# Second-block attention pipeline: output transpose moved to another PSUM bank, projection and residual stages run one step later, waits rearranged

A Trainium2 kernel in raw Bass, reviewed for correctness before it was run.

## The reference

~~~python
import numpy as np
import jax
import jax.numpy as jnp
def _softmax(x, axis=-1):
    return jax.nn.softmax(x, axis=axis)
def _gelu(x):
    return jax.nn.gelu(x, approximate=True)
def _silu(x):
    return jax.nn.silu(x)
def _sigmoid(x):
    return jax.nn.sigmoid(x)
def _layernorm(x, axis=-1, eps=1e-05):
    m = jnp.mean(x, axis=axis, keepdims=True)
    v = jnp.var(x, axis=axis, keepdims=True)
    return (x - m) / jnp.sqrt(v + eps)
def _scatter_add(tgt, idx, src, axis=0):
    return tgt.at[idx].add(src)
def _segment_sum(src, seg, n):
    return jax.ops.segment_sum(src, seg, n)
kernel_name = 'mk_cond_seq_d2_seqx_r8_a44a9b'
def setup_inputs(seed: int=0):
    np.random.seed(seed)
    _w = jnp.asarray
    def _rec_inputs():
        import jax
        import jax.numpy as jnp
        _rk = jax.random.key(seed)
        x = 7.22e-05 + 1 * jax.random.normal(jax.random.fold_in(_rk, 1), (16, 128, 128), jnp.float32)
        _lenS = 128 - jax.random.randint(jax.random.fold_in(_rk, 7), (16,), 0, max(1, 128 // 4) + 1, jnp.int32)
        _lenS2 = 128 - jax.random.randint(jax.random.fold_in(_rk, 8), (16,), 0, max(1, 128 // 4) + 1, jnp.int32)
        cond_1024 = 0.0061147 + 1.02565 * jax.random.normal(jax.random.fold_in(_rk, 11), (16, 128), jnp.float32)
        _validS = jnp.arange(128)[None, :] < _lenS[:, None]
        _validS2 = jnp.arange(128)[None, :] < _lenS2[:, None]
        _causal = jnp.tril(jnp.ones((128, 128), dtype=bool))
        mask_BxS_bk1 = jnp.broadcast_to(_validS[:, :], (16, 128))
        return (x, cond_1024, mask_BxS_bk1)
    x, cond_1024, mask_BxS_bk1 = _rec_inputs()
    def _L0_cond_setup():
        import jax, jax.numpy as jnp
        import numpy as np
        DIM = 128
        MLP_RATIO = 4
        EPS = 1e-06
        def rmsnorm(x, w):
            return x * jax.lax.rsqrt(jnp.mean(x * x, axis=-1, keepdims=True) + EPS) * w
        def film(x, cond, w, b):
            ss = cond @ w + b
            scale, shift = jnp.split(ss, 2, axis=-1)
            return x * (1.0 + scale[:, None, :]) + shift[:, None, :]
        key = jax.random.key(seed)
        ks = jax.random.split(key, 16)
        B, N, D = (4, 256, DIM)
        H = D * MLP_RATIO
        s = lambda fan_in: 1.0 / np.sqrt(fan_in)
        return {'x': jax.random.normal(ks[0], (B, N, D), jnp.float32), 'cond': jax.random.normal(ks[1], (B, D), jnp.float32), 'norm1_w': jnp.ones((D,), jnp.float32), 'film1_w': jax.random.normal(ks[2], (D, 2 * D), jnp.float32) * s(D), 'film1_b': jnp.zeros((2 * D,), jnp.float32), 'q_w': jax.random.normal(ks[3], (D, D), jnp.float32) * s(D), 'q_b': jnp.zeros((D,), jnp.float32), 'k_w': jax.random.normal(ks[4], (D, D), jnp.float32) * s(D), 'k_b': jnp.zeros((D,), jnp.float32), 'v_w': jax.random.normal(ks[5], (D, D), jnp.float32) * s(D), 'v_b': jnp.zeros((D,), jnp.float32), 'proj_w': jax.random.normal(ks[6], (D, D), jnp.float32) * s(D), 'proj_b': jnp.zeros((D,), jnp.float32), 'norm2_w': jnp.ones((D,), jnp.float32), 'film2_w': jax.random.normal(ks[7], (D, 2 * D), jnp.float32) * s(D), 'film2_b': jnp.zeros((2 * D,), jnp.float32), 'mlp_w1': jax.random.normal(ks[8], (D, H), jnp.float32) * s(D), 'mlp_b1': jnp.zeros((H,), jnp.float32), 'mlp_w2': jax.random.normal(ks[9], (H, D), jnp.float32) * s(H), 'mlp_b2': jnp.zeros((D,), jnp.float32)}
    _L0_cond_all = _L0_cond_setup()
    _L0_cond_in = {k: v for k, v in _L0_cond_all.items() if k in ('norm1_w', 'film1_w', 'film1_b', 'q_w', 'q_b', 'k_w', 'k_b', 'v_w', 'v_b', 'proj_w', 'proj_b', 'norm2_w', 'film2_w', 'film2_b', 'mlp_w1', 'mlp_b1', 'mlp_w2', 'mlp_b2')}
    del _L0_cond_all
    def _L1_cond_setup():
        import jax, jax.numpy as jnp
        import numpy as np
        B, N, C = (8, 128, 128)
        H = 16
        HD = C // H
        MLP = 4 * C
        EPS = 1e-06
        def _layernorm(x):
            mu = jnp.mean(x, axis=-1, keepdims=True)
            var = jnp.mean((x - mu) ** 2, axis=-1, keepdims=True)
            return (x - mu) * jax.lax.rsqrt(var + EPS)
        def _modulate(x, shift, scale):
            return x * (1.0 + scale[:, None, :]) + shift[:, None, :]
        def _attention(x, padding_mask, qkv_w, qkv_b, proj_w, proj_b):
            b, n, cdim = x.shape
            qkv = x @ qkv_w.T + qkv_b
            qkv = qkv.reshape(b, n, 3, H, HD).transpose(2, 0, 3, 1, 4)
            q, k, v = (qkv[0], qkv[1], qkv[2])
            scale = HD ** (-0.5)
            attn = jnp.einsum('bhnd,bhmd->bhnm', q, k) * scale
            mask = padding_mask[:, None, :] & padding_mask[:, :, None]
            attn = jnp.where(mask[:, None, :, :], attn, -1000000000.0)
            attn = jax.nn.softmax(attn, axis=-1)
            out = jnp.einsum('bhnm,bhmd->bhnd', attn, v)
            out = out.transpose(0, 2, 1, 3).reshape(b, n, cdim)
            return out @ proj_w.T + proj_b
        key = jax.random.key(seed)
        ks = jax.random.split(key, 12)
        x = jax.random.normal(ks[0], (B, N, C), dtype=jnp.float32)
        c = jax.random.normal(ks[1], (B, C), dtype=jnp.float32)
        lengths = jax.random.randint(ks[2], (B,), N // 2, N + 1)
        padding_mask = jnp.arange(N)[None, :] < lengths[:, None]
        s = 0.02
        qkv_w = jax.random.normal(ks[3], (3 * C, C), dtype=jnp.float32) * s
        qkv_b = jnp.zeros((3 * C,), dtype=jnp.float32)
        proj_w = jax.random.normal(ks[4], (C, C), dtype=jnp.float32) * s
        proj_b = jnp.zeros((C,), dtype=jnp.float32)
        fc1_w = jax.random.normal(ks[5], (MLP, C), dtype=jnp.float32) * s
        fc1_b = jnp.zeros((MLP,), dtype=jnp.float32)
        fc2_w = jax.random.normal(ks[6], (C, MLP), dtype=jnp.float32) * s
        fc2_b = jnp.zeros((C,), dtype=jnp.float32)
        ada_w = jax.random.normal(ks[7], (6 * C, C), dtype=jnp.float32) * s
        ada_b = jnp.zeros((6 * C,), dtype=jnp.float32)
        return {'x': x, 'c': c, 'padding_mask': padding_mask, 'qkv_w': qkv_w, 'qkv_b': qkv_b, 'proj_w': proj_w, 'proj_b': proj_b, 'fc1_w': fc1_w, 'fc1_b': fc1_b, 'fc2_w': fc2_w, 'fc2_b': fc2_b, 'ada_w': ada_w, 'ada_b': ada_b}
    _L1_cond_all = _L1_cond_setup()
    _L1_cond_in = {k: v for k, v in _L1_cond_all.items() if k in ('qkv_w', 'qkv_b', 'proj_w', 'proj_b', 'fc1_w', 'fc1_b', 'fc2_w', 'fc2_b', 'ada_w', 'ada_b')}
    del _L1_cond_all
    return {'x': x, 'cond_1024': cond_1024, 'mask_BxS_bk1': mask_BxS_bk1, 'L0_cond_norm1_w': _L0_cond_in['norm1_w'], 'L0_cond_film1_w': _L0_cond_in['film1_w'], 'L0_cond_film1_b': _L0_cond_in['film1_b'], 'L0_cond_q_w': _L0_cond_in['q_w'], 'L0_cond_q_b': _L0_cond_in['q_b'], 'L0_cond_k_w': _L0_cond_in['k_w'], 'L0_cond_k_b': _L0_cond_in['k_b'], 'L0_cond_v_w': _L0_cond_in['v_w'], 'L0_cond_v_b': _L0_cond_in['v_b'], 'L0_cond_proj_w': _L0_cond_in['proj_w'], 'L0_cond_proj_b': _L0_cond_in['proj_b'], 'L0_cond_norm2_w': _L0_cond_in['norm2_w'], 'L0_cond_film2_w': _L0_cond_in['film2_w'], 'L0_cond_film2_b': _L0_cond_in['film2_b'], 'L0_cond_mlp_w1': _L0_cond_in['mlp_w1'], 'L0_cond_mlp_b1': _L0_cond_in['mlp_b1'], 'L0_cond_mlp_w2': _L0_cond_in['mlp_w2'], 'L0_cond_mlp_b2': _L0_cond_in['mlp_b2'], 'L1_cond_qkv_w': _L1_cond_in['qkv_w'], 'L1_cond_qkv_b': _L1_cond_in['qkv_b'], 'L1_cond_proj_w': _L1_cond_in['proj_w'], 'L1_cond_proj_b': _L1_cond_in['proj_b'], 'L1_cond_fc1_w': _L1_cond_in['fc1_w'], 'L1_cond_fc1_b': _L1_cond_in['fc1_b'], 'L1_cond_fc2_w': _L1_cond_in['fc2_w'], 'L1_cond_fc2_b': _L1_cond_in['fc2_b'], 'L1_cond_ada_w': _L1_cond_in['ada_w'], 'L1_cond_ada_b': _L1_cond_in['ada_b']}
def reference(x, cond_1024, mask_BxS_bk1, L0_cond_norm1_w, L0_cond_film1_w, L0_cond_film1_b, L0_cond_q_w, L0_cond_q_b, L0_cond_k_w, L0_cond_k_b, L0_cond_v_w, L0_cond_v_b, L0_cond_proj_w, L0_cond_proj_b, L0_cond_norm2_w, L0_cond_film2_w, L0_cond_film2_b, L0_cond_mlp_w1, L0_cond_mlp_b1, L0_cond_mlp_w2, L0_cond_mlp_b2, L1_cond_qkv_w, L1_cond_qkv_b, L1_cond_proj_w, L1_cond_proj_b, L1_cond_fc1_w, L1_cond_fc1_b, L1_cond_fc2_w, L1_cond_fc2_b, L1_cond_ada_w, L1_cond_ada_b):
    import jax
    import jax.numpy as jnp
    def _L0_cond_ref(x, cond, norm1_w, film1_w, film1_b, q_w, q_b, k_w, k_b, v_w, v_b, proj_w, proj_b, norm2_w, film2_w, film2_b, mlp_w1, mlp_b1, mlp_w2, mlp_b2):
        import jax, jax.numpy as jnp
        import numpy as np
        DIM = 128
        MLP_RATIO = 4
        EPS = 1e-06
        def rmsnorm(x, w):
            return x * jax.lax.rsqrt(jnp.mean(x * x, axis=-1, keepdims=True) + EPS) * w
        def film(x, cond, w, b):
            ss = cond @ w + b
            scale, shift = jnp.split(ss, 2, axis=-1)
            return x * (1.0 + scale[:, None, :]) + shift[:, None, :]
        B, N, D = x.shape
        x_in = x
        h = film(rmsnorm(x, norm1_w), cond, film1_w, film1_b)
        Q = h @ q_w + q_b
        K = h @ k_w + k_b
        V = h @ v_w + v_b
        scores = jnp.einsum('bnd,bmd->bnm', Q, K) * D ** (-0.5)
        attn = jax.nn.softmax(scores, axis=-1)
        out = jnp.einsum('bnm,bmd->bnd', attn, V)
        x = x_in + (out @ proj_w + proj_b)
        x_in = x
        h = film(rmsnorm(x, norm2_w), cond, film2_w, film2_b)
        h = jax.nn.gelu(h @ mlp_w1 + mlp_b1, approximate=False) @ mlp_w2 + mlp_b2
        return x_in + h
    def _L1_cond_ref(x, c, padding_mask, qkv_w, qkv_b, proj_w, proj_b, fc1_w, fc1_b, fc2_w, fc2_b, ada_w, ada_b):
        import jax, jax.numpy as jnp
        import numpy as np
        B, N, C = (8, 128, 128)
        H = 16
        HD = C // H
        MLP = 4 * C
        EPS = 1e-06
        def _layernorm(x):
            mu = jnp.mean(x, axis=-1, keepdims=True)
            var = jnp.mean((x - mu) ** 2, axis=-1, keepdims=True)
            return (x - mu) * jax.lax.rsqrt(var + EPS)
        def _modulate(x, shift, scale):
            return x * (1.0 + scale[:, None, :]) + shift[:, None, :]
        def _attention(x, padding_mask, qkv_w, qkv_b, proj_w, proj_b):
            b, n, cdim = x.shape
            qkv = x @ qkv_w.T + qkv_b
            qkv = qkv.reshape(b, n, 3, H, HD).transpose(2, 0, 3, 1, 4)
            q, k, v = (qkv[0], qkv[1], qkv[2])
            scale = HD ** (-0.5)
            attn = jnp.einsum('bhnd,bhmd->bhnm', q, k) * scale
            mask = padding_mask[:, None, :] & padding_mask[:, :, None]
            attn = jnp.where(mask[:, None, :, :], attn, -1000000000.0)
            attn = jax.nn.softmax(attn, axis=-1)
            out = jnp.einsum('bhnm,bhmd->bhnd', attn, v)
            out = out.transpose(0, 2, 1, 3).reshape(b, n, cdim)
            return out @ proj_w.T + proj_b
        mod = jax.nn.silu(c) @ ada_w.T + ada_b
        shift_msa, scale_msa, gate_msa, shift_mlp, scale_mlp, gate_mlp = jnp.split(mod, 6, axis=1)
        h = _modulate(_layernorm(x), shift_msa, scale_msa)
        x = x + gate_msa[:, None, :] * _attention(h, padding_mask, qkv_w, qkv_b, proj_w, proj_b)
        h = _modulate(_layernorm(x), shift_mlp, scale_mlp)
        h = jax.nn.gelu(h @ fc1_w.T + fc1_b, approximate=True) @ fc2_w.T + fc2_b
        x = x + gate_mlp[:, None, :] * h
        return x
    x = _L0_cond_ref(x, cond_1024, L0_cond_norm1_w, L0_cond_film1_w, L0_cond_film1_b, L0_cond_q_w, L0_cond_q_b, L0_cond_k_w, L0_cond_k_b, L0_cond_v_w, L0_cond_v_b, L0_cond_proj_w, L0_cond_proj_b, L0_cond_norm2_w, L0_cond_film2_w, L0_cond_film2_b, L0_cond_mlp_w1, L0_cond_mlp_b1, L0_cond_mlp_w2, L0_cond_mlp_b2)
    x = _L1_cond_ref(x, cond_1024, mask_BxS_bk1, L1_cond_qkv_w, L1_cond_qkv_b, L1_cond_proj_w, L1_cond_proj_b, L1_cond_fc1_w, L1_cond_fc1_b, L1_cond_fc2_w, L1_cond_fc2_b, L1_cond_ada_w, L1_cond_ada_b)
    return x
_drawn_inputs = setup_inputs
def setup_inputs(seed=0):
    import zlib
    import numpy as np
    out = dict(_drawn_inputs(seed))
    spreads = {'L0_cond_norm1_w': (1.0, 0.2),
     'L0_cond_film1_b': (0.0, 0.1),
     'L0_cond_q_b': (0.0, 0.1),
     'L0_cond_k_b': (0.0, 0.8),
     'L0_cond_v_b': (0.0, 0.1),
     'L0_cond_proj_b': (0.0, 0.1),
     'L0_cond_norm2_w': (1.0, 0.2),
     'L0_cond_film2_b': (0.0, 0.1),
     'L0_cond_mlp_b1': (0.0, 0.1),
     'L0_cond_mlp_b2': (0.0, 0.1),
     'L1_cond_qkv_b': (0.0, 0.8),
     'L1_cond_proj_b': (0.0, 0.8),
     'L1_cond_fc1_b': (0.0, 0.8),
     'L1_cond_fc2_b': (0.0, 0.8),
     'L1_cond_ada_b': (0.0, 0.8)}
    factors = {'L1_cond_qkv_w': 8.0,
     'L1_cond_proj_w': 8.0,
     'L1_cond_fc1_w': 8.0,
     'L1_cond_fc2_w': 8.0,
     'L1_cond_ada_w': 5.363}
    for name, (base, spread) in spreads.items():
        noise = np.random.default_rng([zlib.crc32(name.encode()), seed]).standard_normal(out[name].shape)
        drawn = base * np.exp(spread * noise) if base else spread * noise
        out[name] = jnp.asarray(drawn.astype(out[name].dtype))
    for name, factor in factors.items():
        out[name] = (out[name] * factor).astype(out[name].dtype)
    return out
~~~

## The kernel before

This version passed the check below.

Parts that the change does not touch are left out, as marked.

~~~python
from contextlib import ExitStack
import concourse.bass as bass
from concourse import mybir
F32 = mybir.dt.float32
F32R = mybir.dt.float32r
BF16 = mybir.dt.bfloat16
I32 = mybir.dt.int32
ALU = mybir.AluOpType
ACT = mybir.ActivationFunctionType
AX = mybir.AxisListType
B, N, C = 16, 128, 128
H, HD = 16, 8
F = 4 * C
FC = F // C
G = 4
EPS = 1e-6
MASKED = -1e9
MASK_ROW, MAX_ROW = HD, HD + 1
TILE = 32
LEAD = 7
_W = [("cond", B), ("film1", 2 * C), ("film2", 2 * C), ("cols0", 16), ("q", C), ("k", C), ("vt", C),
      ("proj", C), ("x_end", 0), ("mlp1", F), ("mlp2", F), ("m_end", 0), ("ada", 6 * C),
# ... lines 23 to 27 left out
W_ALL = _n
_R = [("proj_b", C), ("mlp_b2", C), ("proj1_b", C), ("fc2_b", C), ("gate_b", 2 * C)]
# ... lines 30 to 33 left out
R_ALL = _n
def build(nc, x, weights, rows, mask, gates, out):
    with ExitStack() as ctx:
        def sb(name, shape, dt=F32):
            return ctx.enter_context(nc.sbuf_tensor(name, shape, dt))
        def sem(name):
            return ctx.enter_context(nc.semaphore(name))
        W = sb("W", [128, W_ALL])
        R = sb("R", [128, R_ALL])
# ... lines 43 to 52 left out
        half = sb("half", [N, B])
        ident = sb("ident", [128, 128])
        xn = [sb(f"xn{u}", [N, G, C]) for u in range(2)]
        hT = [sb(f"hT{u}", [C, G, N]) for u in range(2)]
# ... lines 57 to 82 left out
        aug_rows = nc.dram_tensor("aug_rows", (3, B, N), F32, kind="Internal").ap()
# ... lines 84 to 94 left out
        rden = [sb(f"rden{u}", [N, 16]) for u in range(2)]
        on = [sb(f"on{u}", [N, 16, HD]) for u in range(2)]
        onT = [sb(f"onT{u}", [C, N]) for u in range(2)]
        attn = [sb(f"attn{u}", [N, C]) for u in range(2)]
        gated = [sb(f"gated{u}", [N, C]) for u in range(2)]
        ps = ctx.enter_context(nc.psum_tensor("ps", [128, 8, 512], F32))
# ... lines 101 to 110 left out
        COL = {"q_b": 0, "k_b": 1, "v_b": 2, "n1": 3, "n2": 4, "film1": 5, "film2": 7, "mlp_b1": 9}
        COL1 = {"ada": 0, "v_b": 6, "fc1": 7, "q_b": 11, "k_b": 12}
        names = """x_in0 x_in1 x_in2 x_in3 w_film w_attn0 w_ada w_mlp0 w_block1 rows_in mask_in mask_rin gate_out gate_in y_out
# ... lines 114 to 117 left out
            c_pow c_xb c_gp c_xc c_Tx c_h c_Q c_K c_V c_q c_k c_v c_qs c_ks
            c_S c_max c_NT c_nm c_nms0 c_nms1 c_T c_exp c_PV c_oT c_T2 c_rden c_on c_T3 c_onT c_pr c_at c_ga c_res c_st
            d_pow d_xn d_xb d_T d_h d_M1 d_gelu d_M2 d_gm d_gp d_res""".split()
        s = {n: sem(n) for n in names}
        PER_GROUP = 2 * G + 2
        def stats_end(k, g):
            return PER_GROUP * (G * k + g + 1)
        UP = (2, 3, 0, 1)
        K_BANK = (7, 6, 6, 6)
        V_BANK = (4, 6, 6, 6)
        block = ctx.enter_context(nc.Block())
        @block.sync
        def _(sp):
            sp.dma_start(xs[:, 0:G], x[:, 0:G]).then_inc(s["x_in0"], 16)
            for n, (a, b) in enumerate((("q", "x_end"), ("ada", "q1"), ("mlp1", "m_end"), ("q1", None))):
                a, b = W_AT[a], W_AT[b] if b else W_ALL
                sp.dma_start(W[:, a:b], weights[:, a:b]).then_inc(s[("w_attn0", "w_ada", "w_mlp0", "w_block1")[n]], 16)
                if n == 0:
# ... lines 136 to 165 left out
            for b in range(B):
                shift(b)
                if b + G < B and b % G == 0:
                    spread_q(b // G + 1)
                if b + G < B and b % G == 1:
                    spread_k(b // G + 1)
            for n, (b, size) in enumerate(((0, G), (G, G), (2 * G, G), (3 * G, 2), (3 * G + 2, 2))):
                sp.wait_ge(s["d_res"], n + 1)
                sp.dma_start(out[:, b:b + size], xs[:, b:b + size]).then_inc(s["y_out"], 16)
            sp.wait_ge(s["y_out"], 5 * 16)
        @block.tensor
        def _(pe):
            mm = nc.tensor.matmul
            def transposes(dst, src, signal):
                for j in range(G):
                    ins = nc.tensor.transpose(dst[:, j], src[:, j], ident[:])
                ins.then_inc(signal, 1)
            def a_norm(g):
# ... lines 184 to 224 left out
            def m_down(p, g, w2, o_bank, js=range(G)):
                pe.wait_ge(s[p + "gelu"], FC * (g + 1))
                if p == "b_" and g:
                    pe.wait_ge(s["b_res"], g)
                if p == "d_" and g > 1:
                    pe.wait_ge(s["d_gm"], g - 1)
                for j in js:
                    for f in range(FC):
                        ins = mm(bank(o_bank)[:, j], hid[g % 2][:, f, j], w(w2, C, C * f),
                                 start=(f == 0), stop=(f == FC - 1), skip_group_check=True)
                    if j == G - 1 or (p == "d_" and j == G // 2 - 1):
                        ins.then_inc(s[p + "M2"], 1)
            def turn_x(b):
                pe.wait_ge(s["c_xc"], b + 1)
                nc.tensor.transpose(ps[:, 6, N * (b % G):N * (b % G) + N], xc[b % 4][:], ident[:]).then_inc(s["c_Tx"], 1)
            def project_q(g):
                pe.wait_ge(s["c_h"], G * (g + 1))
                mm(ps[:, 6, :], w("q1"), hc[g % 2][:], start=True, stop=True).then_inc(s["c_Q"], 1)
            def project_k(g):
                mm(ps[:, K_BANK[g], :], w("k1"), hc[g % 2][:], start=True, stop=True).then_inc(s["c_K"], 1)
            def project_v(g):
                for j in range(G):
                    ins = mm(bank(V_BANK[g])[:, j], hc[g % 2][:, j], w("v1"), start=True, stop=True,
                             skip_group_check=True)
                ins.then_inc(s["c_V"], 1)
            def scores(b):
                if b % G == 0:
                    pe.wait_ge(s["c_qs"], 64 * (b // G + 1))
                    pe.wait_ge(s["c_ks"], 64 * (b // G + 1))
                if b:
                    pe.wait_ge(s["c_max"], 2 * b)
                if b > 1:
                    pe.wait_ge(s["c_exp"], 2 * (b - 2) + 1)
                for t in range(4):
                    for r in range(4):
                        some = slice(TILE * r, TILE * r + TILE)
                        ins = mm(bank(r)[:, t], q_pad[some, t, b], k_pad[some, t, b], start=True, stop=True,
                                 skip_group_check=True)
                ins.then_inc(s["c_S"], 1)
            def scores_t(b):
                pe.wait_ge(s["c_nms" + "01"[b % 2]], 16 * (b // 2 + 1))
                if b + 1 < B:
                    pe.wait_ge(s["c_max"], 2 * (b + 1) + 1)
                else:
                    pe.wait_ge(s["c_exp"], 2 * (b - 1) + 1)
                if b == 0:
                    pe.wait_ge(s["b_res"], 4)
                    pe.wait_ge(s["c_v"], 1)
                else:
                    pe.wait_ge(s["c_oT"], b)
                if b > 1:
                    pe.wait_ge(s["c_onT"], b - 1)
                for t in range(4):
                    for r in range(4):
                        some = slice(TILE * r, TILE * r + TILE)
                        ins = mm(bank((0, 1, 4, 5)[r])[:, t], k_pad[some, t, b], q_pad[some, t, b], start=True, stop=True,
                                 skip_group_check=True)
                ins.then_inc(s["c_T"], 1)
            def turn_maxima(b):
                pe.wait_ge(s["c_max"], 2 * b + 2)
                nc.tensor.transpose(ps[0:16, 7, 3 * N:4 * N], nm[b % 2][:], ident[:]).then_inc(s["c_NT"], 1)
            def weighted(b):
                pe.wait_ge(s["c_exp"], 2 * b + 2)
                pe.wait_ge(s["c_v"], b // G + 1)
                v = vx[b // G % 2][:, b % G].rearrange("n (e j s c) -> n e j s c", e=2, j=4, s=2)
                p = pT[b % 2].rearrange("n (e s) j q -> n e j s q", e=2)
                for e in range(2):
                    for s2 in range(2):
                        for j in range(4):
                            ins = mm(ps[32 * j:32 * j + 32, 5, N * e:N * e + N], v[:, e, j, s2], p[:, e, j, s2],
                                     start=(s2 == 0), stop=(s2 == 1), skip_group_check=True)
                ins.then_inc(s["c_PV"], 1)
            def back_a(b):
                pe.wait_ge(s["c_oT"], b + 1)
                if b:
                    pe.wait_ge(s["c_at"], b)
                for e in range(2):
                    ins = nc.tensor.transpose(ps[:, 7, 128 * e:128 * e + 128], oT[b % 2][:, e], ident[:])
                ins.then_inc(s["c_T2"], 1)
            def back_b(b):
                pe.wait_ge(s["c_on"], b + 1)
                pe.wait_ge(s["c_exp"], min(2 * (b + 1) + 2, 2 * B))
                nc.tensor.transpose(ps[:, 4, 0:N], on[b % 2][:].rearrange("n h d -> n (h d)"), ident[:]).then_inc(s["c_T3"], 1)
            def back_c(b):
                pe.wait_ge(s["c_onT"], b + 1)
                pe.wait_ge(s["c_nm"], min(b + 3, B))
                pe.wait_ge(s["c_on"], min(b + 1, B))
                mm(ps[:, 7, 3 * N:3 * N + C], onT[b % 2][:], w("proj1"), start=True, stop=True).then_inc(s["c_pr"], 1)
            def step(b):
                if b < B:
                    scores(b)
                if 0 <= b - 3 < B:
                    back_b(b - 3)
                if 0 <= b - 2 < B:
                    weighted(b - 2)
                if b and b + LEAD < B:
                    if b % G == 1:
                        pe.wait_ge(s["c_q"], b // G + 2)
                    elif b % G == 2:
                        pe.wait_ge(s["c_k"], b // G + 2)
                    elif b % G == 3:
                        pe.wait_ge(s["c_v"], b // G + 2)
                    turn_x(b + LEAD)
                if 0 <= b - 3 < B:
                    back_c(b - 3)
                if b == B:
                    m_up("d_", 0, "fc1", 0, UP, slice(0, 2))
                if 0 <= b - 1 < B:
                    scores_t(b - 1)
                if 0 <= b - 2 < B:
                    back_a(b - 2)
                if b < B:
                    turn_maxima(b)
                if b % G < 3 and b // G + 1 < B // G:
                    g = b // G + 1
                    pe.wait_ge(s["c_h"], min(b + LEAD + 1, B))
                    if b % G == 0:
                        project_q(g)
                    elif b % G == 1:
                        pe.wait_ge(s["c_q"], g + 1)
                        project_k(g)
                    else:
                        pe.wait_ge(s["c_k"], g + 1)
                        project_v(g)
            pe.wait_ge(s["w_film"], 16)
            for j in range(4):
                ins = mm(ps[:, 7, B * j:B * j + B], w(("film1", "film2")[j // 2], C, C * (j % 2)), w("cond", B),
                         start=(j == 0), stop=True, skip_group_check=True)
            ins.then_inc(s["film_mm"], 1)
            pe.wait_ge(s["ident_ok"], 2)
            a_norm(0)
            pe.wait_ge(s["w_attn0"], 16)
            mm(ps[:, 6, 0:C], w("vt"), w("proj"), start=True, stop=True).then_inc(s["wvp_mm"], 1)
            pe.wait_ge(s["bcol_ok"], 1)
            mm(ps[:, 5, 0:C], bcol[:], w("proj"), start=True, stop=True).then_inc(s["wvp_mm"], 1)
            a_qk(0, 0)
            a_norm(1)
            a_qk(0, 1)
            a_value(0)
            a_scores(0)
            for g in range(3):
                a_qk(g + 1, 0)
                a_qk(g + 1, 1)
                a_value(g + 1)
                if g < 2:
                    a_norm(g + 2)
                if g == 0:
                    pe.wait_ge(s["bias_ok"], 1)
                a_turn(g)
                if g == 2:
                    m_norm("b_", 0, 4)
                a_scores(g + 1)
                a_weighted(g)
            pe.wait_ge(s["w_mlp0"], 16)
# ... lines 379 to 422 left out
            m_norm("d_", 1, 6)
            pe.wait_ge(s["c_exp"], 2 * B - 1)
            m_up("d_", 0, "fc1", 0, UP, slice(2, 4))
            step(B + 1)
# ... lines 427 to 429 left out
            m_norm("d_", 2, 6)
            pe.wait_ge(s["c_at"], B)
            m_down("d_", 0, "fc2", 7)
            m_up("d_", 2, "fc1", 0, UP)
# ... lines 434 to 440 left out
        def _(act):
            a = nc.scalar.activation
            act.dma_start(W[:, 0:W_AT["q"]], weights[:, 0:W_AT["q"]]).then_inc(s["w_film"], 16)
            act.dma_start(R[:, :], rows.partition_broadcast(128)).then_inc(s["rows_in"], 16)
            act.dma_start(mask_i, mask.rearrange("b n -> (b n)").partition_broadcast(128)).then_inc(s["mask_in"], 16)
            act.dma_start(mask_ri[:], mask).then_inc(s["mask_rin"], 16)
            act.wait_ge(s["w_film"], 16)
            a(cond_e[:], w("cond", B), ACT.Exp, scale=-1.0).then_inc(s["silu_e"], 1)
            def affine(p, g, k, src):
                act.wait_ge(s[p + "T"], g + 1)
                for j in range(G):
                    b = G * g + j
# ... lines 453 to 455 left out
            def a_kv(g):
                act.wait_ge(s["a_K"], g + 1)
                a(kT[g % 2][:], bank(2), ACT.Identity, bias=col("cols0", COL["k_b"])).then_inc(s["a_kT"], 1)
                act.wait_ge(s["a_V"], g + 1)
                a(v0[g % 2][:], bank(3), ACT.Copy).then_inc(s["a_v"], 1)
            def a_exp(g):
                u = g % 2
                act.wait_ge(s["a_max"], g + 1)
                for j in range(G):
                    a(p0[u][:, j], bank(4 + 3 * u)[:, j], ACT.Exp, bias=amax[:, u, j:j + 1],
                      accum_out=aden[:, u, j:j + 1]).then_inc(s["a_exp"], 1)
            act.wait_ge(s["film_ok"], 2)
            affine("a_", 0, 0, bank(0))
            act.wait_ge(s["wvp_mm"], 1)
            a(wvp[:], ps[:, 6, 0:C], ACT.Copy).then_inc(s["wvp_ok"], 1)
            affine("a_", 1, 0, bank(0))
            a_kv(0)
            a_exp(0)
            for g in range(1, 4):
                a_kv(g)
                if g < 3:
                    affine("a_", g + 1, 0, bank(0))
                else:
                    affine("b_", 0, 1, bank(4))
                a_exp(g)
            def gelus(p, g, func, bcols, bat, h_bank, chunks=range(FC), some=slice(None)):
                for f in chunks[some]:
                    act.wait_ge(s[p + "M1"], FC * g + chunks.index(f) + 1)
                    if g > 1:
                        act.wait_ge(s[p + "M2"], (g - 1) * (2 if p == "d_" else 1))
                    a(hid[g % 2][:, f], bank(h_bank + f), func, bias=col(bcols, bat + f)).then_inc(s[p + "gelu"], 1)
            gelus("b_", 0, ACT.Gelu, "cols0", COL["mlp_b1"], 0)
            affine("b_", 1, 1, bank(4))
            gelus("b_", 1, ACT.Gelu, "cols0", COL["mlp_b1"], 0)
            affine("b_", 2, 1, bank(4))
            gelus("b_", 2, ACT.Gelu, "cols0", COL["mlp_b1"], 0)
            affine("b_", 3, 1, bank(4))
            def front_h(b):
                act.wait_ge(s["c_Tx"], {0: G, G: LEAD + 1}.get(b, b + 1))
                act.wait_ge(s["ada_ok"], 1)
                a(hc[b // G % 2][:, b % G], bank(6)[:, b % G], ACT.Identity, bias=shift[:, 2, b:b + 1],
                  scale=scale[:, 2, b:b + 1]).then_inc(s["c_h"], 1)
            def front_k(g):
                act.wait_ge(s["c_K"], g + 1)
                if g:
                    act.wait_ge(s["c_ks"], 64 * g)
                a(k_sb[:], bank(K_BANK[g]), ACT.Identity, bias=col("cols1", COL1["k_b"])).then_inc(s["c_k"], 1)
            def front_v(g):
                act.wait_ge(s["c_V"], g + 1)
                v = ps[:, V_BANK[g], :].rearrange("n (a k d) -> n a k d", k=2, d=HD)
                slots = vx[g % 2][:].rearrange("n b (a z) -> n (b a) z", z=64)
                for k in range(2):
                    ins = a(slots[:, :, 48 * k:48 * k + HD], v[:, :, k], ACT.Copy)
                ins.then_inc(s["c_v"], 1)
            def weights_of(b, e):
                act.wait_ge(s["c_T"], b + 1)
                a(pT[b % 2][:, 2 * e:2 * e + 2], ps[:, 4 * e:4 * e + 2, :].rearrange("n r (t q) -> n r t q", t=4),
                  ACT.Exp, scale=HD ** -0.5).then_inc(s["c_exp"], 1)
            def turned_o(b):
                act.wait_ge(s["c_T3"], b + 1)
                a(onT[b % 2][:], ps[:, 4, 0:N], ACT.Copy).then_inc(s["c_onT"], 1)
            def back_o(b):
                act.wait_ge(s["c_PV"], b + 1)
                a(oT[b % 2][:], ps[:, 5, 0:2 * N].rearrange("p (e n) -> p e n", e=2), ACT.Copy).then_inc(s["c_oT"], 1)
            def projected(b):
                act.wait_ge(s["c_pr"], b + 1)
                if b > 1:
                    act.wait_ge(s["c_ga"], b - 1)
                a(attn[b % 2][:], ps[:, 7, 3 * N:3 * N + C], ACT.Copy).then_inc(s["c_at"], 1)
            def step(b):
                if 0 <= b - 2 < B - 1:
                    weights_of(b - 2, 1)
                if b % G == 2 and b // G + 1 < B // G:
                    front_k(b // G + 1)
                elif b % G == 3 and b // G + 1 < B // G:
                    front_v(b // G + 1)
                if 0 <= b - 3 < B:
                    turned_o(b - 3)
                if 0 <= b - 2 < B:
                    back_o(b - 2)
                if b and b + LEAD < B:
                    front_h(b + LEAD)
                if 0 <= b - 3 < B:
                    projected(b - 3)
                if 0 <= b - 1 < B:
                    weights_of(b - 1, 0)
            gelu = ACT.Gelu_apprx_tanh
            def d_gelus(g, some=slice(None)):
                gelus("d_", g, gelu, "cols1", COL1["fc1"], 0, UP, some)
            for b in range(G):
                front_h(b)
            front_k(0)
            gelus("b_", 3, ACT.Gelu, "cols0", COL["mlp_b1"], 0)
            act.wait_ge(s["c_vinit"], 2)
            front_v(0)
            for b in range(G, 2 * G):
                front_h(b)
            act.wait_ge(s["spare_ok"], 1)
            a(spare[:], spare[:], ACT.Exp)
            for b in range(B):
                step(b)
            affine("d_", 0, 3, bank(6))
            step(B)
            weights_of(B - 1, 1)
            affine("d_", 1, 3, bank(6))
            d_gelus(0, slice(0, 1))
            step(B + 1)
            d_gelus(0, slice(1, 2))
            step(B + 2)
            d_gelus(0, slice(2, 4))
            d_gelus(1)
            affine("d_", 2, 3, bank(6))
            d_gelus(2)
            affine("d_", 3, 3, bank(6))
            d_gelus(3)
        @block.vector
        def _(dve):
            v = nc.vector
            v.memset(half[:], -0.5).then_inc(s["half_ok"], 1)
            v.memset(spare[:], 0.0).then_inc(s["spare_ok"], 1)
            v.memset(q_pad[:].rearrange("p t b n -> p (t b n)"), 0.0).then_inc(s["pad_zero"], 1)
            def statistics(k, g):
                ok = s["stats_ok"]
                base = stats_end(k, g) - PER_GROUP
                if base:
                    dve.wait_ge(ok, base)
                for j in range(G):
                    v.bn_stats(bn[:, j], xs[:, G * g + j]).then_inc(ok, 1)
                for j in range(G):
                    dve.wait_ge(ok, base + j + 1)
                    v.bn_aggr(agg[:, j], bn[:, j]).then_inc(ok, 1)
                ve = var_eps[:, k, G * g:G * g + G]
                dve.wait_ge(ok, base + 2 * G)
                if k < 2:
                    v.tensor_tensor(mean_sq[:], agg[:, :, 0], agg[:, :, 0], ALU.mult).then_inc(ok, 1)
                    dve.wait_ge(ok, base + 2 * G + 1)
                    v.scalar_tensor_tensor(out=ve, in0=agg[:, :, 1], scalar=EPS, in1=mean_sq[:], op0=ALU.add, op1=ALU.add)\
                        .then_inc(ok, 1)
                else:
                    v.tensor_copy(mean[:, 0, G * g:G * g + G], agg[:, :, 0]).then_inc(ok, 1)
                    v.tensor_scalar(ve, agg[:, :, 1], EPS, None, ALU.add).then_inc(ok, 1)
            def d_norm(g):
                dve.wait_ge(s["d_pow"], g + 1)
                if g > 1:
                    dve.wait_ge(s["d_T"], g - 1)
# ... lines 601 to 676 left out
            def d_residual(g, j, n):
                b = G * g + j
                dve.wait_ge(s["d_M2"], 2 * g + (j + n) // 2)
                rows = slice(j, j + n)
                o = bank(6 if n < G and j else (7, 5)[g % 2])[:, rows]
                v.tensor_tensor(gmul[g % 2][:, rows], o, gate[:, b:b + n, 1, :], ALU.mult).then_inc(s["d_gm"], 1)
                dve.wait_ge(s["d_gm"], g + 1 + j // 2)
                dve.wait_ge(s["d_xb"], g + 1)
                v.tensor_tensor(xs[:, b:b + n], gmul[g % 2][:, rows], xb[:, b:b + n], ALU.add).then_inc(s["d_res"], 1)
            dve.wait_ge(s["ada_mm"], 1)
            for n, j in enumerate((1, 4, 0, 3)):
                dst = scale[:, 2 + n, :] if n < 2 else shift[:, n, :]
                ins = v.tensor_scalar(dst, ps[:, 7, B * n:B * n + B], col("cols1", COL1["ada"] + j),
                                      1.0 if n < 2 else 0.0, ALU.add, ALU.add)
            ins.then_inc(s["ada_ok"], 1)
            v.tensor_tensor(gate_rows[:].rearrange("b g c -> b (g c)"), ps[0:B, 7, C:3 * C], row("gate_b", 2 * C)[0:B, :],
                            ALU.add).then_inc(s["gate_ok"], 1)
            v.tensor_tensor(pbias1[:], ps[:, 7, 3 * C:4 * C], row("proj1_b"), ALU.add).then_inc(s["pbias_ok"], 1)
            b_residual(0)
            statistics(2, 0)
            def front_q(g):
                dve.wait_ge(s["c_Q"], g + 1)
                dve.wait_ge(s["maskb_ok"], 1)
                if g:
                    dve.wait_ge(s["c_qs"], 64 * g)
                v.scalar_tensor_tensor(out=q_sb[:], in0=bank(6), scalar=col("cols1", COL1["q_b"]),
                                       in1=mask_b[:, G * g:G * g + G], op0=ALU.add, op1=ALU.mult).then_inc(s["c_q"], 1)
            def maxima(b):
                dve.wait_ge(s["c_S"], b + 1)
                for e in range(2):
                    v.tensor_reduce(nm[b % 2][:, 8 * e:8 * e + 8],
                                    ps[:, 2 * e:2 * e + 2, :].rearrange("n r (t k) -> n (r t) k", t=4), AX.X, ALU.max,
                                    negate=True).then_inc(s["c_max"], 1)
            def turned_max(b):
                dve.wait_ge(s["c_NT"], b + 1)
                v.tensor_copy(nmT[b % 2][:], ps[0:16, 7, 3 * N:4 * N]).then_inc(s["c_nm"], 1)
            def normalise(b):
                o = ps[:, 7, 0:256].rearrange("n (h z) -> n h z", z=16)
                dve.wait_ge(s["c_T2"], b + 1)
                v.reciprocal(rden[b % 2][:], o[:, :, HD]).then_inc(s["c_rden"], 1)
                dve.wait_ge(s["c_rden"], b + 1)
                v.tensor_tensor(on[b % 2][:], o[:, :, 0:HD], rden[b % 2][:].unsqueeze(2).broadcast_to((N, 16, HD)), ALU.mult)\
                    .then_inc(s["c_on"], 1)
            def next_statistics(b):
                dve.wait_ge(s["c_res"], b + 1)
                v.bn_stats(bn_c[:], xs[:, b]).then_inc(s["c_st"], 1)
                dve.wait_ge(s["c_st"], 4 * b + 1)
                v.bn_aggr(agg_c[:], bn_c[:]).then_inc(s["c_st"], 1)
                dve.wait_ge(s["c_st"], 4 * b + 2)
                v.tensor_scalar(var_eps[:, 3, b:b + 1], agg_c[:, 1:2], EPS, None, ALU.add).then_inc(s["c_st"], 1)
                v.tensor_copy(mean[:, 1, b:b + 1], agg_c[:, 0:1]).then_inc(s["c_st"], 1)
            def step(b):
                if b < B:
                    maxima(b)
                    turned_max(b)
                if 0 <= b - 2 < B:
                    normalise(b - 2)
                if b % G == 0 and b // G + 1 < B // G:
                    front_q(b // G + 1)
                if 0 <= b - 4 < B:
                    next_statistics(b - 4)
            b_residual(1)
            front_q(0)
            statistics(2, 1)
            b_residual(2)
            statistics(2, 2)
            b_residual(3)
            statistics(2, 3)
            for b in range(B - 1):
                step(b)
            d_norm(0)
            step(B - 1)
            d_norm(1)
            for b in range(B, B + 4):
                step(b)
                if b == B + 1:
                    d_norm(2)
            d_norm(3)
            for g in range(3):
                d_residual(g, 0, G)
            d_residual(3, 0, 2)
            d_residual(3, 2, 2)
        @block.gpsimd
        def _(pool):
            p = nc.gpsimd
            p.memset(ident[:], 0.0).then_inc(s["ident_ok"], 1)
            pool.wait_ge(s["ident_ok"], 1)
            p.affine_select(out=ident[:], in_=ident[:], compare_op=ALU.not_equal, fill=1.0, base=0,
                            pattern=[[-1, 128]], channel_multiplier=1).then_inc(s["ident_ok"], 1)
            p.memset(aug[:, 2, :], 1.0).then_inc(s["aug_ok"], 1)
            p.memset(k_pad[:].rearrange("p t b n -> p (t b n)"), 0.0).then_inc(s["pad_zero"], 1)
            def root(k, g, signal):
                if k < 3:
                    pool.wait_ge(s["stats_ok"], stats_end(k, g))
                else:
                    pool.wait_ge(s["c_st"], 4 * G * (g + 1))
                pool.wait_ge(s["half_ok"], 1)
                p.tensor_tensor(rstd[:, k, G * g:G * g + G], var_eps[:, k, G * g:G * g + G], half[:, 0:G], ALU.pow)\
                    .then_inc(signal, 1)
            def bias_add(g, bias, signal):
                b = G * g
                p.tensor_tensor(xb[:, b:b + G], xs[:, b:b + G], bias.unsqueeze(1).broadcast_to((N, G, C)), ALU.add)\
                    .then_inc(signal, 1)
            def norm(k, g, p_):
                root(k, g, s[p_ + "pow"])
                pool.wait_ge(s[p_ + "pow"], g + 1)
                if g > 1:
                    pool.wait_ge(s[p_ + "T"], g - 1)
                elif k == 1:
                    pool.wait_ge(s["a_T"], g + 3)
# ... lines 787 to 792 left out
            pool.wait_ge(s["w_film"], 16)
            p.tensor_scalar(bcol[:], ident[:], 0.0, col("cols0", COL["v_b"]), ALU.mult, ALU.add).then_inc(s["bcol_ok"], 1)
            norm(0, 1, "a_")
            pool.wait_ge(s["bias_ok"], 1)
# ... lines 797 to 809 left out
                ins.then_inc(s["c_vinit"], 1)
            def next_bias(g):
                pool.wait_ge(s["a_res"], G * (g + 1))
                bias_add(g, row("mlp_b2"), s["b_xb"])
            pool.wait_ge(s["rows_in"], 16)
            norm(1, 0, "b_")
            next_bias(0)
            pool.wait_ge(s["w_ada"], 16)
            p.tensor_scalar(bcol1[:], ident[:], 0.0, col("cols1", COL1["v_b"]), ALU.mult, ALU.add).then_inc(s["bcol_ok"], 1)
            pool.wait_ge(s["mask_rin"], 16)
            p.tensor_scalar(aug[:, 0, :], mask_ri[:], 1.0, 0.0, ALU.mult, ALU.add).then_inc(s["aug_ok"], 1)
            p.tensor_scalar(aug[:, 1, :], mask_ri[:], -MASKED, MASKED, ALU.mult, ALU.add).then_inc(s["aug_ok"], 1)
            norm(1, 1, "b_")
            next_bias(1)
            pool.wait_ge(s["mask_in"], 16)
            p.tensor_scalar(mask_b[:].rearrange("p b n -> p (b n)"), mask_i, 1.0, 0.0,
                            ALU.mult, ALU.add).then_inc(s["maskb_ok"], 1)
            norm(1, 2, "b_")
            next_bias(2)
            norm(1, 3, "b_")
            next_bias(3)
            def front_x(b):
                pool.wait_ge(s["c_pow"], b // G + 1)
                if b > 3:
                    pool.wait_ge(s["c_Tx"], b - 3)
                p.tensor_scalar(xc[b % 4][:], xs[:, b], mean[:, 0, b:b + 1], rstd[:, 2, b:b + 1], ALU.subtract, ALU.mult)\
                    .then_inc(s["c_xc"], 1)
            def prepare(b):
                p.tensor_tensor(gtmp[:, b % 2], gate[:, b, 0, :], pbias1[:], ALU.mult).then_inc(s["c_gp"], 1)
                pool.wait_ge(s["c_gp"], b + 1)
                p.tensor_tensor(xb[:, b], xs[:, b], gtmp[:, b % 2], ALU.add).then_inc(s["c_xb"], 1)
            def residual(b):
                pool.wait_ge(s["c_at"], b + 1)
                p.tensor_tensor(gated[b % 2][:], attn[b % 2][:], gate[:, b, 0, :], ALU.mult).then_inc(s["c_ga"], 1)
                pool.wait_ge(s["c_ga"], b + 1)
                pool.wait_ge(s["c_xb"], b + 1)
                p.tensor_tensor(xs[:, b], gated[b % 2][:], xb[:, b], ALU.add).then_inc(s["c_res"], 1)
            for b in range(LEAD + 1):
                if b % G == 0:
                    root(2, b // G, s["c_pow"])
                front_x(b)
            pool.wait_ge(s["gate_in"], 16)
            pool.wait_ge(s["pbias_ok"], 1)
            for b in range(B + 3):
                if b + LEAD + 1 < B:
                    if (b + LEAD + 1) % G == 0:
                        root(2, (b + LEAD + 1) // G, s["c_pow"])
                    front_x(b + LEAD + 1)
                if b < B:
                    prepare(b)
                if 0 <= b - 3 < B:
                    residual(b - 3)
                    if (b - 3) % G == 0 and b > 3:
                        root(3, (b - 3) // G - 1, s["d_pow"])
            def d_bias(g):
                b = G * g
                pool.wait_ge(s["c_res"], b + G)
                p.tensor_tensor(gtmp[:], gate[:, b:b + G, 1, :], row("fc2_b").unsqueeze(1).broadcast_to((N, G, C)),
                                ALU.mult).then_inc(s["d_gp"], 1)
                pool.wait_ge(s["d_gp"], g + 1)
                p.tensor_tensor(xb[:, b:b + G], xs[:, b:b + G], gtmp[:], ALU.add).then_inc(s["d_xb"], 1)
                pool.wait_ge(s["d_xb"], g + 1)
            d_bias(0)
            root(3, 3, s["d_pow"])
            for g in range(1, 4):
                d_bias(g)
def kernel(**inputs):
    import numpy as np
    import concourse.bacc as bacc
    from concourse.bass_utils import run_bass_kernel_spmd
    a = {k: np.asarray(v) for k, v in inputs.items()}
    l0 = {k[8:]: v for k, v in a.items() if k.startswith("L0_cond_")}
    l1 = {k[8:]: v for k, v in a.items() if k.startswith("L1_cond_")}
    def columns(*vectors):
        cols = np.concatenate([v.reshape(-1, 128) for v in vectors]).T
        return np.concatenate([cols, np.zeros((128, 16 - cols.shape[1]), np.float32)], axis=1)
    r, d, t = np.meshgrid(np.arange(4), np.arange(HD), np.arange(4), indexing="ij")
    order = ((r // 2 * 8 + 2 * t + r % 2) * HD + d).reshape(-1)
    packed = {
        "cond": a["cond_1024"].T, "film1": l0["film1_w"], "film2": l0["film2_w"],
        "cols0": columns(l0["q_b"], l0["k_b"], l0["v_b"], l0["norm1_w"], l0["norm2_w"], l0["film1_b"],
                         l0["film2_b"], l0["mlp_b1"]),
        "q": l0["q_w"], "k": l0["k_w"], "vt": l0["v_w"].T, "proj": l0["proj_w"], "mlp1": l0["mlp_w1"],
        "mlp2": l0["mlp_w2"].reshape(FC, 128, C).transpose(1, 0, 2).reshape(128, F),
        "ada": l1["ada_w"].T,
        "cols1": columns(l1["ada_b"], l1["qkv_b"][2 * C:], l1["fc1_b"], l1["qkv_b"][order], l1["qkv_b"][C + order]),
        "q1": l1["qkv_w"][order].T, "k1": l1["qkv_w"][C + order].T, "v1": l1["qkv_w"][2 * C:].T,
        "proj1": l1["proj_w"].T, "fc1": l1["fc1_w"].T,
        "fc2": l1["fc2_w"].T.reshape(FC, 128, C).transpose(1, 0, 2).reshape(128, F),
    }
    ada_b = l1["ada_b"].reshape(6, C)
    in_map = {
        "x": np.ascontiguousarray(a["x"].transpose(1, 0, 2)),
        "weights": np.ascontiguousarray(np.concatenate([packed[n] for n, size in _W if size], axis=1)),
        "rows": np.concatenate([l0["proj_b"], l0["mlp_b2"], l1["proj_b"], l1["fc2_b"],
                                ada_b[2], ada_b[5]]),
        "mask": a["mask_BxS_bk1"].astype(np.int32),
    }
    nc = bacc.Bacc("TRN2", target_bir_lowering=False, num_devices=1)
    aps = [nc.dram_tensor(n, v.shape, mybir.dt.from_np(v.dtype), kind="ExternalInput").ap() for n, v in in_map.items()]
    gates = nc.dram_tensor("gates", (B, 2 * C), F32, kind="Internal").ap()
    out = nc.dram_tensor("out", (N, B, C), F32, kind="ExternalOutput").ap()
    build(nc, *aps, gates, out)
    result = run_bass_kernel_spmd(nc, [in_map], core_ids=[0])
    return np.ascontiguousarray(result.results[0]["out"].transpose(1, 0, 2))
~~~

## The change

The per-batch transpose of the normalised attention output moves from PSUM bank 4 to free columns of bank 7, so `scores_t` and `back_b` no longer wait on each other's use of bank 4. The projection, its evacuation, the residual and the next statistics run one step later in the steady state, which lets each engine reach them with their inputs already present. From step `B` on, the old spacing returns: that step handles two batches, so the tail is no longer than before. Waits on `c_onT`, `c_pr` and `c_at` are re-cut to keep bank 7 serial among TensorE, ScalarE and VectorE.

~~~diff
--- before.py
+++ after.py
@@ -271,10 +271,8 @@
                     pe.wait_ge(s["b_res"], 4)
                     pe.wait_ge(s["c_v"], 1)
                 else:
                     pe.wait_ge(s["c_oT"], b)
-                if b > 1:
-                    pe.wait_ge(s["c_onT"], b - 1)
                 for t in range(4):
                     for r in range(4):
                         some = slice(TILE * r, TILE * r + TILE)
                         ins = mm(bank((0, 1, 4, 5)[r])[:, t], k_pad[some, t, b], q_pad[some, t, b], start=True, stop=True,
@@ -296,37 +294,42 @@
                 ins.then_inc(s["c_PV"], 1)
             def back_a(b):
                 pe.wait_ge(s["c_oT"], b + 1)
                 if b:
-                    pe.wait_ge(s["c_at"], b)
+                    pe.wait_ge(s["c_at"], b - 1 if b < B - 2 else b)
+                    pe.wait_ge(s["c_onT"], b)
                 for e in range(2):
                     ins = nc.tensor.transpose(ps[:, 7, 128 * e:128 * e + 128], oT[b % 2][:, e], ident[:])
                 ins.then_inc(s["c_T2"], 1)
             def back_b(b):
                 pe.wait_ge(s["c_on"], b + 1)
-                pe.wait_ge(s["c_exp"], min(2 * (b + 1) + 2, 2 * B))
-                nc.tensor.transpose(ps[:, 4, 0:N], on[b % 2][:].rearrange("n h d -> n (h d)"), ident[:]).then_inc(s["c_T3"], 1)
+                nc.tensor.transpose(ps[:, 7, 2 * N:3 * N], on[b % 2][:].rearrange("n h d -> n (h d)"), ident[:]).then_inc(s["c_T3"], 1)
             def back_c(b):
                 pe.wait_ge(s["c_onT"], b + 1)
                 pe.wait_ge(s["c_nm"], min(b + 3, B))
-                pe.wait_ge(s["c_on"], min(b + 1, B))
                 mm(ps[:, 7, 3 * N:3 * N + C], onT[b % 2][:], w("proj1"), start=True, stop=True).then_inc(s["c_pr"], 1)
             def step(b):
                 if b < B:
                     scores(b)
-                if 0 <= b - 3 < B:
+                if b >= B:
+                    if b == B:
+                        back_c(B - 4)
                     back_b(b - 3)
                 if 0 <= b - 2 < B:
                     weighted(b - 2)
+                if 0 <= b - 3 < B - 3:
+                    back_b(b - 3)
                 if b and b + LEAD < B:
                     if b % G == 1:
                         pe.wait_ge(s["c_q"], b // G + 2)
                     elif b % G == 2:
                         pe.wait_ge(s["c_k"], b // G + 2)
                     elif b % G == 3:
                         pe.wait_ge(s["c_v"], b // G + 2)
                     turn_x(b + LEAD)
-                if 0 <= b - 3 < B:
+                if 0 <= b - 4 < B - 4:
+                    back_c(b - 4)
+                if b >= B:
                     back_c(b - 3)
                 if b == B:
                     m_up("d_", 0, "fc1", 0, UP, slice(0, 2))
                 if 0 <= b - 1 < B:
@@ -512,9 +515,11 @@
                 a(pT[b % 2][:, 2 * e:2 * e + 2], ps[:, 4 * e:4 * e + 2, :].rearrange("n r (t q) -> n r t q", t=4),
                   ACT.Exp, scale=HD ** -0.5).then_inc(s["c_exp"], 1)
             def turned_o(b):
                 act.wait_ge(s["c_T3"], b + 1)
-                a(onT[b % 2][:], ps[:, 4, 0:N], ACT.Copy).then_inc(s["c_onT"], 1)
+                if b:
+                    act.wait_ge(s["c_pr"], b)
+                a(onT[b % 2][:], ps[:, 7, 2 * N:3 * N], ACT.Copy).then_inc(s["c_onT"], 1)
             def back_o(b):
                 act.wait_ge(s["c_PV"], b + 1)
                 a(oT[b % 2][:], ps[:, 5, 0:2 * N].rearrange("p (e n) -> p e n", e=2), ACT.Copy).then_inc(s["c_oT"], 1)
             def projected(b):
@@ -528,15 +533,21 @@
                 if b % G == 2 and b // G + 1 < B // G:
                     front_k(b // G + 1)
                 elif b % G == 3 and b // G + 1 < B // G:
                     front_v(b // G + 1)
-                if 0 <= b - 3 < B:
+                if b == B:
+                    projected(B - 4)
+                if b >= B:
                     turned_o(b - 3)
                 if 0 <= b - 2 < B:
                     back_o(b - 2)
+                if 0 <= b - 3 < B - 3:
+                    turned_o(b - 3)
+                if 0 <= b - 4 < B - 4:
+                    projected(b - 4)
                 if b and b + LEAD < B:
                     front_h(b + LEAD)
-                if 0 <= b - 3 < B:
+                if b >= B:
                     projected(b - 3)
                 if 0 <= b - 1 < B:
                     weights_of(b - 1, 0)
             gelu = ACT.Gelu_apprx_tanh
@@ -732,9 +743,13 @@
                 if 0 <= b - 2 < B:
                     normalise(b - 2)
                 if b % G == 0 and b // G + 1 < B // G:
                     front_q(b // G + 1)
-                if 0 <= b - 4 < B:
+                if 0 <= b - 5 < B and b < B:
+                    next_statistics(b - 5)
+                if b >= B:
+                    if b == B:
+                        next_statistics(B - 5)
                     next_statistics(b - 4)
             b_residual(1)
             front_q(0)
             statistics(2, 1)
@@ -856,12 +871,13 @@
                         root(2, (b + LEAD + 1) // G, s["c_pow"])
                     front_x(b + LEAD + 1)
                 if b < B:
                     prepare(b)
-                if 0 <= b - 3 < B:
-                    residual(b - 3)
-                    if (b - 3) % G == 0 and b > 3:
-                        root(3, (b - 3) // G - 1, s["d_pow"])
+                for k in (b - 4,) if b < B else (B - 4, B - 3) if b == B else (b - 3,):
+                    if k >= 0:
+                        residual(k)
+                        if k % G == 0 and k:
+                            root(3, k // G - 1, s["d_pow"])
             def d_bias(g):
                 b = G * g
                 pool.wait_ge(s["c_res"], b + G)
                 p.tensor_tensor(gtmp[:], gate[:, b:b + G, 1, :], row("fc2_b").unsqueeze(1).broadcast_to((N, G, C)),
~~~

## The check

The check is the build for the chip, then a run in the instruction-level simulator with its race detector on. The run must end, and the outputs must be finite and agree with the reference within bounds. The ways it can end:

A. it passes
B. a data race: two accesses to the same memory (SBUF, PSUM or DRAM) that nothing orders, a PSUM bank conflict among them
C. a semaphore race: a wait that different increments can meet, or an increment or clear that is not ordered with a wait and can change what the wait sees
D. deadlock or hang: instructions wait on each other for ever, whether the build finds the cycle, the simulator stops, or the run times out
E. NaN or inf turns up in an output or on the way
F. wrong values: finite, but they differ from the reference by more than the check allows
G. a read of memory that was never written or still holds another tile's data, or an access out of bounds
H. the build refuses the kernel: no space, an operand or instruction that the hardware rules do not allow, or a check of the builder such as low-precision accumulation
I. the chip stops the program with an error

## The review, before the run

**Bank 7 layout.** Columns 0:256 hold `back_a` output, read by VectorE `normalise`. Columns 256:384 hold `back_b`, read by ScalarE `turned_o`. Columns 384:512 are shared by `turn_maxima` (read by VectorE `turned_max`) and `back_c` (read by ScalarE `projected`). The PSUM page of the Trainium skill says two engines in one bank and quadrant collide even at different columns, so the whole bank must be serial.

**Steady state, 4 <= b < 16.**
- `back_b(b-3)` waits `c_on >= b-2`. `normalise(b-3)` runs in VectorE step b-1, after `turned_max(b-1)`, so both VectorE readers are finished.
- `back_c(b-4)` waits only `c_nm >= b-1`, although the last reader of its columns makes `c_nm` equal to b. The preceding `back_b` covers the gap through VectorE order. Relying on engine order is already normal here: `front_v` signals only its last instruction.
- `turned_o(b-3)` waits `c_pr >= b-3`, so it cannot read while `back_c(b-4)` writes.
- `back_a(b-2)` waits `c_at >= b-3` and `c_onT >= b-2`, which closes both ScalarE reads.

This part is safe.

**Step b = B = 16.** The order is reversed: `back_c(B - 4)` is issued before `back_b(b - 3)`.
- `back_c(12)` waits `c_onT >= 13`, which `back_a(13)` already required in step 15, and `c_nm >= min(12 + 3, 16) = 15`.
- `turn_maxima(15)` wrote `ps[0:16, 7, 3 * N:4 * N]` at the end of TensorE step 15. Its reader, `turned_max(15)`, raises `c_nm` to 16. The wait for 15 is met by `turned_max(14)`.
- The latest `c_on` wait seen by TensorE is 13, from `back_b(12)`. That is `normalise(12)` in VectorE step 14, before `turned_max(15)`.
- `scores(16)` does not exist. `turn_maxima(15)` waits `c_max >= 32`, which precedes `turned_max(15)` on VectorE. If the omitted lines put the first `d_` norm transpose here, it depends on `d_norm(0)`, which VectorE runs before `step(B - 1)`.

Nothing visible therefore orders VectorE's read of columns 384:512 before TensorE's overwrite of the same bytes. `normalise(13)` also reads the bank unordered with that write. The old `back_c(13)` at this step waited `c_nm >= 16`.

The same step has a second exposure. After `back_c(12)` signals `c_pr = 13`, ScalarE `projected(12)` reads bank 7. TensorE proceeds to `back_b(13)`, which writes bank 7 and waits only `c_on >= 14`. No `c_at >= 13` stands between them.

**Steps 17 and 18.** `back_a(14)` and `back_a(15)` use the stricter `c_at >= b`, and `back_b` comes first again, so these are serial.

**Removed waits on bank 4.** `scores_t` still waits `c_oT >= b`. On ScalarE, `back_o(b-1)` follows `weights_of(b-1, 1)`, so banks 4 and 5 are free. Dropping the `c_exp` wait in `back_b` is sound because it no longer touches bank 4.

**Counts.** `back_b`, `back_c`, `turned_o`, `projected`, `residual` and `next_statistics` each cover 0..15 once, in order. `root(3, 2)` waits `c_st >= 48`, reached by `next_statistics(11)` in VectorE step 16.

**Deadlock.** `next_statistics(11)` follows `normalise(14)`, which needs `back_a(14)`, then `projected(13)`, then `c_ga >= 12`. `residual(11)` supplies that in Pool iteration 15. `turned_o(13)` needs `back_c(12)`, issued earlier. No cycle found.

**SBUF reuse.** `onT` is guarded by `c_pr >= b` and `attn` by `c_ga >= b-1`. `bn_c` and `agg_c` are protected by the `c_st` waits even when called twice in step 16. Shapes, dtypes and numerics are unchanged.

**Least trusted place:** `back_c(B - 4)` at step `B`, with its `c_nm` threshold of 15.

A 8%, B 84%, C 1%, D 3%, E 1%, F 2%, G 1%, H 0%, I 0%
Forecast: B.

## The result

The version failed with a data race.

~~~text
PsumBankConflict: PSUM bank conflict (core 0): DVE READ(ps) and the earlier PE WRITE(ps) both use PSUM bank 7, partitions 0-31, and nothing orders them: the earlier instruction is PE instruction #1031 and engine DVE is only synchronized with PE instructions through #1026. Two engines may not access one 2048-byte PSUM bank within the same 32-partition quadrant at the same time, reads included and whether or not their bytes overlap (here partitions 0-127 on PE and 0-15 on DVE): the bank is one single-ported RAM per partition and the hardware does not arbitrate. On trn2 the NEFF runs to completion and NRT reports TRAINIUM_NC_ERROR_TYPE_PSUM_COLLISION (NRT_EXEC_COMPLETED_WITH_ERR, code 1004), a colliding read can return corrupted data and a colliding Activation or DVE write is mostly dropped; measured for every pairing of a PE write, an Activation read or write and a DVE read or write in one block, clean across quadrants and across banks. Order the two with a semaphore wait, or put them on different banks. (neuron-cc's scheduler fences such pairs, in a pass concourse does not run; Tile serializes the accesses to each PSUM bank.)
Prior Instruction I-1518 :  PE Matmult wait:S[c_nm]>=15 out=[dt.float32@ps_set+3968:[[4096, 128], [1, 128]]] in=[dt.float32@W_set+3248:[[4400, 128], [1, 128]], dt.float32@onT0_set:[[128, 128], [1, 128]]] start_tensor_calc=True stop_tensor_calc=True tile_size=(128, 128) tile_position=(0, 0)  update:S[c_pr]++1
Current Instruction I-2706 : DVE TensorCopy wait:S[c_NT]>=16 out=[dt.float32@nmT1_set:[[128, 16], [1, 128]]] in=[dt.float32@ps_set+3968:[[4096, 16], [1, 128]]]  update:S[c_nm]++1
~~~

## The repair

A later version passed the same check. Against the failing version:

~~~diff
--- before.py
+++ after.py
@@ -299,27 +299,27 @@
                     pe.wait_ge(s["c_onT"], b)
                 for e in range(2):
                     ins = nc.tensor.transpose(ps[:, 7, 128 * e:128 * e + 128], oT[b % 2][:, e], ident[:])
                 ins.then_inc(s["c_T2"], 1)
             def back_b(b):
                 pe.wait_ge(s["c_on"], b + 1)
                 nc.tensor.transpose(ps[:, 7, 2 * N:3 * N], on[b % 2][:].rearrange("n h d -> n (h d)"), ident[:]).then_inc(s["c_T3"], 1)
             def back_c(b):
                 pe.wait_ge(s["c_onT"], b + 1)
-                pe.wait_ge(s["c_nm"], min(b + 3, B))
+                pe.wait_ge(s["c_nm"], min(b + 4, B))
                 mm(ps[:, 7, 3 * N:3 * N + C], onT[b % 2][:], w("proj1"), start=True, stop=True).then_inc(s["c_pr"], 1)
             def step(b):
                 if b < B:
                     scores(b)
                 if b >= B:
+                    back_b(b - 3)
                     if b == B:
                         back_c(B - 4)
-                    back_b(b - 3)
                 if 0 <= b - 2 < B:
                     weighted(b - 2)
                 if 0 <= b - 3 < B - 3:
                     back_b(b - 3)
                 if b and b + LEAD < B:
                     if b % G == 1:
                         pe.wait_ge(s["c_q"], b // G + 2)
                     elif b % G == 2:
                         pe.wait_ge(s["c_k"], b // G + 2)
~~~

## Which parts matter

Each of these was run through the same check:

- only the part of the repair at lines 308 to 308 (from `pe.wait_ge(s["c_nm"], min(b + 3, B))`) of the failing version: failed with a data race ("PsumBankConflict: PSUM bank conflict (core 0): PE WRITE(ps) and the earlier DVE READ(ps) both use PSUM bank 7, partitions 0-31, and nothing orders them: the earlier instruction is DVE instruction #298 and engine PE is only synchronized with DVE instructions through #297. Two engines may not access one 2048-byte PSUM bank within the same 32-partition quadrant at the same time, reads included and whether or not their bytes overlap (here partitions 0-127 on DVE and 0-127 on PE): the bank is one single-ported RAM per partition and the hardware does not arbit")
- only the part of the repair at lines 314 to 316 (from `if b == B:`) of the failing version: passed the check

## Why

The fault is the order at step `B` = 16 of TensorE's `step`, with a `c_nm` threshold one too low for `turned_max(15)`. There `back_c(B - 4)`, batch 12, is issued before `back_b(b - 3)`, batch 13.

`back_c(12)` writes `ps[:, 7, 3 * N:3 * N + C]`. That is bank 7 from element 7·512 + 384 = 3968, the offset in both printed instructions. Its waits are `c_onT` >= 13 and `c_nm` >= min(12 + 3, 16) = 15. The second is the `wait:S[c_nm]>=15` on the printed matmul, and `onT0` fits an even batch.

The printed VectorE copy waits `c_NT` >= 16 and writes `nmT1`, so it is `turned_max(15)`. It reads the same columns on partitions 0-15. It raises `c_nm` from 15 to 16, so a wait for 15 is met by `turned_max(14)` and does not hold the matmul back. TensorE's latest `c_on` wait is 13, from `back_b(12)` in step 15. That is `normalise(12)`, in VectorE step 14, which is before `turned_max(15)`.

From the other side, VectorE's `c_NT` wait covers TensorE only as far as `turn_maxima(15)`. The message puts VectorE at #1026 and the matmul at #1031. The printed code has only `back_c(12)`'s own waits between the two; the rest lies in lines left out. The checker reports the matmul as the earlier access, so the copy was unordered against an overwrite of its own source.

VectorE step 15 runs `maxima(15)`, `turned_max(15)`, then `normalise(13)`, which also reads bank 7, columns 0:256, on all 128 partitions. That is a second pair open against the same matmul.

In the steady state the same loose threshold does no harm. There `back_b(b - 3)` comes before `back_c(b - 4)`, and its wait `c_on` >= b - 2 names `normalise(b - 3)`, which follows `turned_max(b - 1)` on VectorE.

The runs of parts decide between the two pieces of the repair:

- Threshold `min(b + 4, B)` alone: `back_c(12)` now waits `c_nm` >= 16, which orders it after `turned_max(15)`. The check still fails, with TensorE synchronised through VectorE #297 and the conflict at #298, a read on partitions 0-127. The instruction after `turned_max(15)` in VectorE code order is the `reciprocal` of `normalise(13)`, which fits. The printed message is cut before it names the instructions, so this is read from the code.
- Order alone: passes. `back_b(13)` waits `c_on` >= 14, raised by the last instruction of `normalise(13)`. Both of its reads, and `turned_max(15)` before them, are then done when `back_c(12)` follows on TensorE.

The swap is therefore the cure, and a real one: a semaphore wait now stands before the write. With the swap in place the threshold change is not needed.

By the code, the swap also closes another pair that no run reported. In the failing order `back_b(13)` could write bank 7 while ScalarE's `projected(12)` read it, with no `c_at` >= 13 between them. After the swap `projected(12)` waits for `c_pr` = 13, which comes after both writes. The next TensorE write to bank 7 in the printed part of `step` is `back_c(13)`. It waits `c_onT` >= 14, and `turned_o(13)` raises that after `projected(12)`. Whether the checker would have stopped on this pair was not run.

## On a chip

Yes: nothing orders a TensorE write and VectorE reads in one bank and quadrant. The PSUM page says such a pair, if it overlaps, ends the run with status 1004 and can return wrong data, and by the code the matmul also overwrites the very columns that `turned_max(15)` reads. Whether the two would meet in time on a chip is not shown.

## The review in hindsight

The review named the failing pair. The step that decided it was listing, for `back_c(12)`, the value each wait really has (`c_nm` 15, `c_on` 13) against the VectorE instruction that would have to be finished, `turned_max(15)` with `c_nm` 16. It also saw that the `back_b` that covers the loose threshold in the steady state no longer comes first at step `B`.

Its side remark, "`normalise(13)` also reads the bank unordered with that write", is what the threshold-only run fits. Its second exposure, `projected(12)` against `back_b(13)`, agrees with the code but no run reported it. Its finding that the steady state is safe with the loose threshold is supported by the order-only run, which passed with `min(b + 3, B)` unchanged.

## What to carry to other kernels

When a stage is moved one step later in a software pipeline, recompute every wait threshold that was written as an offset from the batch number. A threshold that is one too low may be hidden by a neighbouring instruction's wait, so check the special first and last steps where the issue order differs. For a shared PSUM bank, list every reader and writer on every engine whatever its columns: here raising one threshold covered one reader and left the next one open.
